# A change to a kernel

A Trainium2 kernel in raw Bass. Each change is traced through the code before it is run; then its result is given, and at the end why.

## The inputs

From the reference program:

~~~python
kernel_name = 'mk_adaln_d1_jaxref_r4_9dfe2f'
~~~

The reference program's inputs, by name, type and shape:

~~~text
L0_attn_x: float32 [4, 512, 512]
L0_attn_wq_down: float32 [512, 192]
L0_attn_wq_up: float32 [192, 2048]
L0_attn_wq_rope: float32 [192, 1024]
L0_attn_wkv_down: float32 [512, 128]
L0_attn_wk_up: float32 [128, 2048]
L0_attn_wv_up: float32 [128, 2048]
L0_attn_wk_rope: float32 [512, 64]
L0_attn_wo: float32 [2048, 512]
L0_ffn_router_w: float32 [16, 512]
L0_ffn_w_gate: float32 [16, 512, 352]
L0_ffn_w_up: float32 [16, 512, 352]
L0_ffn_w_down: float32 [16, 352, 512]
L0_ffn_sh_gate: float32 [512, 1408]
L0_ffn_sh_up: float32 [512, 1408]
L0_ffn_sh_down: float32 [1408, 512]
L0_ffn_sh_gate_w: float32 [512, 1]
L0_c: float32 [4, 512]
L0_wmod: float32 [512, 3072]
~~~

## The kernel

This version passes the check below. Parts that the changes do not touch are left out, as marked.

~~~python
from contextlib import ExitStack
import concourse.bass as bass
from concourse import mybir
F32 = mybir.dt.float32
F32R = mybir.dt.float32r
BF16 = mybir.dt.bfloat16
U32 = mybir.dt.uint32
I32 = mybir.dt.int32
ALU = mybir.AluOpType
ACT = mybir.ActivationFunctionType
AX = mybir.AxisListType
P = 128
B, L, H = 4, 512, 512
NH, HD, RD = 16, 128, 64
QR, KVR = 192, 128
E, TOPK, IM, ISH = 16, 4, 352, 1408
N = B * L
KC = H // P
TT = L // P
NT = N // P
QX = QR - P
SCALE = 1.0 / float(HD + RD) ** 0.5
# ... lines 23 to 25 left out
HG = 4
NG = NH // HG
# ... lines 28 to 30 left out
RW = E + 1
TS = 256
TILES = N * TOPK // TS + E
CHUNKS = TILES * TS // P
IC = [(0, 128), (128, 128), (256, 96)]
NI = len(IC)
WIDTH = [max(256, (i + 1) * P) for i in range(TT)]
def r32(ap):
    return ap.bitcast(F32)
# ... lines 40 to 43 left out
def hold(eng, sem, value, passed):
    eng.wait_ge(sem, value)
    eng.sem_inc(passed, 1)
def setup_block(nc, t, d):
    with ExitStack() as ctx:
        def sb(name, shape, dt=F32):
            return ctx.enter_context(nc.sbuf_tensor(name, shape, dt))
        def sem(name):
            return ctx.enter_context(nc.semaphore(name))
# ... lines 53 to 59 left out
        mod_rows = sb("mod_rows", [B, 4, H])
# ... lines 61 to 72 left out
        ps = ctx.enter_context(nc.psum_tensor("ps_setup", [P, 8, 512], F32))
# ... lines 74 to 80 left out
        wo_loaded = [sem(f"wo_loaded{quarter}") for quarter in range(NG)]
# ... lines 82 to 110 left out
        def load_wo(sp, quarter):
            first = quarter * HG
            sp.dma_start(wo[:, first % (2 * HG):first % (2 * HG) + HG, :],
                         d["wo"].rearrange("(h p) n -> p h n", p=HD)[:, first:first + HG, :]).then_inc(
                wo_loaded[quarter], 16)
        @block.sync
        def _(sp):
            sp.dma_start(c_row[:, :], d["c"]).then_inc(c_loaded, 16)
            sp.dma_start(t["ident"][:, :], d["ident"]).then_inc(consts_loaded, 16)
# ... lines 120 to 127 left out
            for h in range(NH):
# ... lines 129 to 131 left out
                sp.dma_start(r32(d["head_w"][h]), r32(head_w[:, h % 2, :, :].rearrange("p s c -> p (s c)"))).then_inc(
# ... lines 133 to 136 left out
            for par in range(2):
                sp.wait_ge(head_stored[par], 16 * NH // 2)
# ... lines 139 to 157 left out
        def _(act):
# ... lines 159 to 171 left out
            for dst, src, at, width in pieces:
                act.dma_start(down_raw[:, :, dst:dst + width], src[:, :, at:at + width]).then_inc(down_loaded, 16)
            act.dma_start(rw_row[0:E, :], d["router_w"]).then_inc(router_loaded, 16)
            act.dma_start(rw_row[E:RW, :], d["sh_gate_w"].rearrange("n a -> a n")).then_inc(router_loaded, 16)
            for name in ("rope_q", "rope_kc", "rope_ks"):
                act.dma_start(t[name][:, :], d[name]).then_inc(tables_loaded, 16)
            for h in range(NH):
# ... lines 179 to 182 left out
                nc.scalar.activation(head_w[:, h % 2, 2, :], ps[:, M_PS[h % 2], P:2 * P], ACT.Copy).then_inc(m_hi, 1)
                act.wait_ge(o_mm, h + 1)
                nc.scalar.activation(t["wo_hi"][:, h, :], ps[:, O_PS[h % 2], :], ACT.Copy).then_inc(o_hi, 1)
# ... lines 186 to 191 left out
            act.dma_start(d["mod_rows"], mod_rows[:, :, :]).then_inc(gates_stored, 16)
            act.wait_ge(gates_stored, 16)
        def turn(pe, h):
            if h % (NH // 2) == 0:
                pe.wait_ge(up_loaded[h // (NH // 2)], 64)
            if h >= 2:
                pe.wait_ge(turned_copied, h - 1)
            cols = slice(h * HD, (h + 1) * HD)
            bank = T_PS[h % 2]
            ident = t["ident"]
            nc.tensor.transpose(ps[:, bank, 0:P], wq_up[:, cols], ident[:, :])
            nc.tensor.transpose(ps[:, bank, P:P + QX], wq_up1[:, cols], ident[0:QX, 0:QX])
            nc.tensor.transpose(ps[:, bank, P + QX:2 * P], wq_up1[:, cols], ident[0:QX, 0:QX])
            nc.tensor.transpose(ps[:, bank, 2 * P:3 * P], wk_up[:, cols], ident[:, :])
            nc.tensor.transpose(ps[:, bank, 3 * P:4 * P], wv_up[:, cols], ident[:, :]).then_inc(turned, 1)
        @block.tensor
        def _(pe):
# ... lines 209 to 215 left out
            for h in range(NH):
# ... lines 217 to 226 left out
                if h % HG == 0:
                    pe.wait_ge(wo_loaded[h // HG], 16)
# ... lines 229 to 253 left out
        def split_products(dve, h):
            dve.wait_ge(m_hi, h + 1)
            nc.vector.tensor_tensor(head_w[:, h % 2, 1, :], ps[:, M_PS[h % 2], 0:P], r32(head_w[:, h % 2, 0, :]),
                                    ALU.subtract).then_inc(m_lo, 1)
            nc.vector.tensor_tensor(head_w[QX:P, h % 2, 2, :], ps[QX:P, M_PS[h % 2], P:2 * P],
                                    r32(head_w[QX:P, h % 2, 2, :]), ALU.subtract).then_inc(m_lo, 1)
            dve.wait_ge(rope_hi, h + 1)
            for half in range(2):
                out = slice(half * RD, (half + 1) * RD)
                nc.vector.tensor_tensor(head_w[QX:P, h % 2, 5, out], wqr1[QX:P, h * RD:(h + 1) * RD],
                                        r32(head_w[QX:P, h % 2, 5, out]), ALU.subtract).then_inc(rope1_lo, 1)
            dve.wait_ge(o_hi, h + 1)
            nc.vector.tensor_tensor(t["wo_lo"][:, h, :], ps[:, O_PS[h % 2], :], r32(t["wo_hi"][:, h, :]),
                                    ALU.subtract).then_inc(o_lo, 1)
        def take_mod(dve, j):
# ... lines 269 to 275 left out
            if kind < 2:
                nc.vector.tensor_scalar_add(mod_rows[:, 2 + kind, :], ps[0:B, C_PS, :], float(kind)).then_inc(
# ... lines 278 to 281 left out
            nc.vector.scalar_tensor_tensor(gate_abs[:, :], gate_row[:, :], -1.0, gate_row[:, :],
                                           ALU.mult, ALU.max).then_inc(gate_step, 1)
            nc.vector.tensor_scalar(gate_sgn[:, :], gate_row[:, :], 0.0, 2.0, ALU.is_ge,
                                    ALU.mult).then_inc(gate_step, 1)
# ... lines 286 to 288 left out
            nc.vector.scalar_tensor_tensor(mod_rows[:, half, :], gate_sgn[:, :], -1.0, gate_abs[:, :],
                                           ALU.add, ALU.mult).then_inc(gates_ready, 1)
        @block.vector
        def _(dve):
# ... lines 293 to 296 left out
            nc.vector.reciprocal(c_silu[:, :], c_silu[:, :]).then_inc(c_step, 1)
            dve.wait_ge(c_step, 2)
            nc.vector.tensor_tensor(c_silu[:, :], c_row[:, :], c_silu[:, :], ALU.mult).then_inc(c_step, 1)
            dve.wait_ge(consts_loaded, 32)
            nc.vector.tensor_copy(t["mask"][:, :], mask_f[:, :]).then_inc(mask_ready, 1)
            nc.vector.tensor_copy(t["ident_b"][:, :], t["ident"][:, :]).then_inc(mask_ready, 1)
# ... lines 303 to 305 left out
            for h in range(NH):
# ... lines 307 to 314 left out
                if h == NMOD + 1:
                    dve.wait_ge(router_mm, 1)
                    nc.vector.tensor_copy(t["router_T"][:, :, :].rearrange("p k e -> p (k e)"),
                                          ps[:, R_PS, 0:KC * RW]).then_inc(router_ready, 1)
# ... lines 319 to 322 left out
                if 2 <= h <= KC + 1:
                    dve.wait_ge(down_hi, h - 1)
                    nc.vector.tensor_tensor(t["down_lo"][:, h - 2, :], down_raw[:, h - 2, :],
                                            r32(t["down_hi"][:, h - 2, :]), ALU.subtract).then_inc(down_lo, 1)
            split_products(dve, NH - 1)
def attention_block(nc, t, d):
    with ExitStack() as ctx:
        def sb(name, shape, dt=F32):
            return ctx.enter_context(nc.sbuf_tensor(name, shape, dt))
        def sem(name):
            return ctx.enter_context(nc.semaphore(name))
# ... lines 334 to 339 stand in the diff
        stats = sb("stats", [P, TT, 6])
        mv = sb("mv", [P, TT, 2])
        std = sb("std", [P, TT])
        rstd = sb("rstd", [P, TT])
        mod_b = sb("mod_b", [P, 2 * KC])
# ... lines 345 to 349 left out
        kv_hi = sb("kv_hi", [P, L], F32R)
        kv_lo = sb("kv_lo", [P, L], F32R)
        kr_hi = sb("kr_hi", [P, L], F32R)
        kr_lo = sb("kr_lo", [P, L], F32R)
        v_hi = sb("v_hi", [P, TT, KVR], F32R)
# ... lines 355 to 360 stand in the diff
        qr_lo = sb("qr_lo", [P, 2, L], F32R)
        mx = sb("mx", [P, 2, TT])
        nmx = sb("nmx", [P, 2, TT])
        sums = sb("sums", [P, 2, TT])
        rsum = sb("rsum", [P, 2, TT])
        pt_hi = sb("pt_hi", [P, TT, L], F32R)
        pt_lo = sb("pt_lo", [P, TT, L], F32R)
        gated = sb("gated", [P, 2, H])
        ps = ctx.enter_context(nc.psum_tensor("ps_attn", [P, 8, 512], F32))
        QC, QRP, S0, PT, CT = 0, 1, 2, 6, 7
        PROJ = [0, 1, 6, 7, 2]
        x_loaded = sem("x_loaded")
        ga_loaded = sem("ga_loaded")
        head_loaded = [sem(f"head_loaded{par}") for par in range(2)]
        x1_stored = sem("x1_stored")
        h2_stored = sem("h2_stored")
        mod_loaded = sem("mod_loaded")
        scaled_ready = sem("scaled_ready")
# ... lines 379 to 384 stand in the diff
        normed_T = sem("normed_T")
        mod_ready = sem("mod_ready")
        full_ready = sem("full_ready")
        h_hi_ready = sem("h_hi_ready")
        h_lo_ready = sem("h_lo_ready")
        proj_mm = sem("proj_mm")
        lat_hi = sem("lat_hi")
        lat_lo = sem("lat_lo")
        kv_full_ready = sem("kv_full_ready")
        kr_parts = sem("kr_parts")
        kr_full_ready = sem("kr_full_ready")
# ... lines 396 to 402 stand in the diff
        qr_hi_ready = sem("qr_hi_ready")
        qr_lo_ready = sem("qr_lo_ready")
        qc_hi_ready = sem("qc_hi_ready")
        qc_lo_ready = sem("qc_lo_ready")
        scores_mm = sem("scores_mm")
        mx_ready = sem("mx_ready")
        nmx_ready = sem("nmx_ready")
        exp_done = sem("exp_done")
# ... lines 411 to 414 left out
        pt_lo_ready = sem("pt_lo_ready")
        ctx_mm = sem("ctx_mm")
        ctx_hi_ready = sem("ctx_hi_ready")
        ctx_lo_ready = sem("ctx_lo_ready")
        out_mm = sem("out_mm")
        gated_ready = sem("gated_ready")
# ... lines 421 to 427 stand in the diff
                for semaphore in seeded:
                    pool.sem_inc(semaphore, 1)
        def after(eng, semaphore, n):
            eng.wait_ge(semaphore, n + 1)
        block = ctx.enter_context(nc.Block())
        def steps(eng, b, step):
            step(b, 0, 0, first=True)
            with eng.Fori(0, NG - 1) as g:
                for j in range(1, HG + 1):
                    step(b, g * HG + j, j)
            for j in range(1, HG + 1):
                step(b, (NG - 1) * HG + j, j, last=(j >= HG - 1), tail=(j == HG))
        def at_head(b, k):
# ... lines 441 to 470 stand in the diff
                for part, ready, name in ((h_hi, h_hi_ready, "h2_hi"), (h_lo, h_lo_ready, "h2_lo")):
# ... lines 472 to 477 stand in the diff
        def _(pool):
# ... lines 479 to 485 stand in the diff
            def rope_low(b, k, par):
                n = at_head(b, k)
                pool.wait_ge(qr_hi_ready, n + 1)
                nc.gpsimd.tensor_tensor(qr_lo[:, par, :], qr_full[:, :], r32(qr_hi[:, par, :]),
                                        ALU.subtract).then_inc(qr_lo_ready, 1)
# ... lines 491 to 497 stand in the diff
                        nc.gpsimd.tensor_tensor(xt[:, tile, :], xt[:, tile, :], gated[:, tile % 2, :],
                                                ALU.add).then_inc(x_added, 1)
            with pool.Fori(0, B) as b:
                after(pool, h2_stored, b * 48)
                h_lows(b * 2)
                pool.wait_ge(kr_parts, b * 2 + 2)
                nc.gpsimd.tensor_tensor(full[:, 3, :], full[:, 1, :], full[:, 2, :], ALU.add).then_inc(
                    kr_full_ready, 1)
                pool.wait_ge(lat_hi, b * 5 + 5)
                nc.gpsimd.tensor_tensor(kr_lo[:, :], full[:, 3, :], r32(kr_hi[:, :]), ALU.subtract).then_inc(
                    kr_lo_ready, 1)
                rope_low(b, 0, 0)
# ... lines 510 to 523 stand in the diff
            def query_high(b, k, par):
                after(act, qc_mm, at_head(b, k) + 1)
                nc.scalar.activation(qc_hi[:, par, :], ps[:, QC, :], ACT.Copy).then_inc(qc_hi_ready, 1)
            def probs_high(b, k, i):
                done = at_head(b, k) * TT
                act.wait_ge(probs_T, done + (i + 1))
                if i == 0:
                    after(act, ctx_mm, at_head(b, k))
                nc.scalar.activation(pt_hi[:, 0:i + 1, i * P:(i + 1) * P],
                                     ps[:, PT, 0:(i + 1) * P].rearrange("p (k q) -> p k q", q=P),
                                     ACT.Copy).then_inc(pt_hi_ready, 1)
            def exps(b, k, par, i):
                act.wait_ge(nmx_ready, at_head(b, k) * TT + (i + 1))
                nc.scalar.activation(probs[:, par, i, 0:(i + 1) * P], ps[:, S0 + i, 0:(i + 1) * P], ACT.Exp,
                                     bias=nmx[:, par, i:i + 1], scale=SCALE,
                                     accum_out=sums[:, par, i:i + 1]).then_inc(exp_done, 1)
            def step(b, k, j, first=False, last=False, tail=False):
                for i in range(TT):
# ... lines 542 to 545 left out
                    if not tail:
                        exps(b, k, j % 2, i)
                if not first:
                    after(act, ctx_mm, at_head(b, k))
                    if j == 1:
# ... lines 551 to 558 stand in the diff
                act.wait_ge(v_T, b + 1)
                nc.scalar.activation(v_hi[:, :, :].rearrange("p t c -> p (t c)"), ps[:, 3, :], ACT.Copy).then_inc(
                    lat_hi, 1)
                act.wait_ge(kr_full_ready, b + 1)
# ... lines 563 to 578 stand in the diff
                for bank, slot, mm, free in ((QRP, 3, qr_mm, qr_full_ready), (QC, 0, qc_mm, qc_lo_ready)):
                    after(pe, free, n)
                    three(nc, ps[:, bank, :], head_w[:, par, slot, :], head_w[:, par, slot + 1, :], q0_hi[:, :],
                          q0_lo[:, :], True, False)
                    nc.tensor.matmul(ps[:, bank, :], head_w[:, par, slot + 2, :], q1_hi2[:, :], start=False,
# ... lines 584 to 586 left out
            def score(b, k, par, i, first):
                n = at_head(b, k)
                if i == 0:
                    after(pe, qc_lo_ready, n + 1)
                    after(pe, qr_lo_ready, n + 1)
                after(pe, exp_done, n * TT if first else n * TT + (i + 1 - TT))
                out = ps[:, S0 + i, 0:WIDTH[i]]
                q, keys = slice(i * P, (i + 1) * P), slice(0, WIDTH[i])
                three(nc, out, qc_hi[:, par, q], qc_lo[:, par, q], kv_hi[:, keys], kv_lo[:, keys], True, False)
                nc.tensor.matmul(ps[:, S0 + i, i * P:(i + 1) * P], t["ident_b"][:, :], t["mask"][:, :], start=False,
                                 stop=False, skip_group_check=True)
                three(nc, out, qr_hi[:, par, q], qr_lo[:, par, q], kr_hi[:, keys], kr_lo[:, keys], False,
                      True).then_inc(scores_mm, 1)
            def turn_probs(b, k, par, i, after_out=False):
                n = at_head(b, k)
                pe.wait_ge(probs_ready, n * TT + (i + 1))
                after(pe, pt_lo_ready, n * TT + i)
                if after_out:
                    after(pe, gated_ready, n)
                for c in range(i + 1):
                    last = nc.tensor.transpose(ps[:, PT, c * P:(c + 1) * P], probs[:, par, i, c * P:(c + 1) * P],
                                               t["ident"][:, :])
                last.then_inc(probs_T, 1)
            def context(b, k):
# ... lines 611 to 619 left out
                nc.tensor.matmul(ps[:, CT, :], v_lo[:, 0, :], pt_hi[:, 0, :], start=False,
                                 stop=True).then_inc(ctx_mm, 1)
            def project_out(b, k):
                n = at_head(b, k)
                after(pe, ctx_lo_ready, n)
                for tile in range(TT):
                    bank = PT + tile % 2
                    if tile >= 2:
                        after(pe, gated_ready, n - HG + (tile - 1))
                    for j in range(HG):
                        q = slice(tile * P, (tile + 1) * P)
                        head = bass.ds(k + (j - HG), 1) if not isinstance(k, int) else slice(k + j - HG, k + j - HG + 1)
# ... lines 632 to 634 left out
                        last = nc.tensor.matmul(ps[:, bank, :], ctx_lo[:, j, q], w_hi, start=False,
                                                stop=(j == HG - 1))
                    last.then_inc(out_mm, 1)
            def step(b, k, j, first=False, last=False, tail=False):
                for i in range(TT):
# ... lines 640 to 643 left out
                    if not tail:
                        score(b, k, j % 2, i, first)
                if not first:
                    context(b, k - 1)
                if j == HG:
# ... lines 649 to 655 stand in the diff
                    cols = slice(m * P, (m + 1) * P)
                    for c in range(KC):
                        last = three(nc, ps[:, bank, :], t["down_hi"][:, c, cols], t["down_lo"][:, c, cols],
                                     h_hi[:, c, :], h_lo[:, c, :], c == 0, c == KC - 1)
                    last.then_inc(proj_mm, 1)
                pe.wait_ge(kv_full_ready, b + 1)
                for i in range(TT):
                    last = nc.tensor.transpose(ps[:, 3, i * P:(i + 1) * P], full[:, 0, i * P:(i + 1) * P],
                                               t["ident"][:, :])
                last.then_inc(v_T, 1)
                pe.wait_ge(lat_lo, b * 4 + 2)
                queries(b, 0, 0)
# ... lines 668 to 675 stand in the diff
                    for c in range(KC):
                        last = nc.tensor.matmul(ps[:, PT, i * RW:(i + 1) * RW], full[:, c, i * P:(i + 1) * P],
                                                t["router_T"][:, c, :], start=(c == 0), stop=(c == KC - 1))
# ... lines 679 to 704 stand in the diff
                        nc.vector.tensor_copy(full[:, c, :], ps[:, S0 + c, :]).then_inc(full_ready, 1)
# ... lines 706 to 711 stand in the diff
                n = at_head(b, k)
                dve.wait_ge(qr_mm, n + 1)
                after(dve, qr_lo_ready, n)
                nc.vector.tensor_tensor(qr_full[:, :], ps[:, QRP, :], t["rope_q"][:, :], ALU.mult).then_inc(
                    qr_full_ready, 1)
                after(dve, qr_full_ready, n + 1)
                nc.vector.tensor_copy(qr_hi[:, par, :], qr_full[:, :]).then_inc(qr_hi_ready, 1)
                dve.wait_ge(qc_hi_ready, n + 1)
                low(qc_lo[:, par, :], ps[:, QC, :], qc_hi[:, par, :], qc_lo_ready)
            def probs_low(b, k, i):
                dve.wait_ge(pt_hi_ready, at_head(b, k) * TT + (i + 1))
                out = (slice(None), slice(0, i + 1), slice(i * P, (i + 1) * P))
                low(pt_lo[out], ps[:, PT, 0:(i + 1) * P].rearrange("p (k q) -> p k q", q=P), pt_hi[out],
                    pt_lo_ready)
            def maxima(b, k, par, i):
                done = at_head(b, k) * TT
                dve.wait_ge(scores_mm, done + (i + 1))
                nc.vector.reduce_max(mx[:, par, i:i + 1], ps[:, S0 + i, 0:(i + 1) * P], AX.X).then_inc(mx_ready, 1)
                dve.wait_ge(mx_ready, done + (i + 1))
                nc.vector.tensor_scalar(nmx[:, par, i:i + 1], mx[:, par, i:i + 1], -SCALE, None,
                                        ALU.mult).then_inc(nmx_ready, 1)
            def normalize(b, k, par, i):
                done = at_head(b, k) * TT
                after(dve, exp_done, done + (i + 1))
                nc.vector.reciprocal(rsum[:, par, i:i + 1], sums[:, par, i:i + 1]).then_inc(rsum_ready, 1)
                dve.wait_ge(rsum_ready, done + (i + 1))
                nc.vector.tensor_scalar(probs[:, par, i, 0:(i + 1) * P], probs[:, par, i, 0:(i + 1) * P],
                                        rsum[:, par, i:i + 1], None, ALU.mult).then_inc(probs_ready, 1)
            def step(b, k, j, first=False, last=False, tail=False):
                for i in range(TT):
# ... lines 742 to 745 left out
                    if not tail:
# ... lines 747 to 749 left out
                if not tail:
                    normalize(b, k, j % 2, TT - 1)
                if not first:
                    dve.wait_ge(ctx_hi_ready, at_head(b, k))
                    low(ctx_lo[:, j - 1, :], ps[:, CT, :], ctx_hi[:, j - 1, :], ctx_lo_ready)
                if j == HG:
                    for tile in range(TT):
                        done = at_head(b, k) - HG + tile
                        after(dve, out_mm, done + 1)
                        if tile >= 2:
# ... lines 760 to 771 stand in the diff
                low(q1_lo[:, :], ps[0:QX, 1, :], q1_hi2[0:QX, :], lat_lo)
                dve.wait_ge(lat_hi, b * 5 + 3)
                nc.vector.tensor_copy(full[:, 0, :], ps[:, 6, :]).then_inc(kv_full_ready, 1)
                low(kv_lo[:, :], ps[:, 6, :], kv_hi[:, :], lat_lo)
                dve.wait_ge(proj_mm, b * 5 + 5)
                nc.vector.tensor_tensor(full[:, 1, :], ps[:, 7, :], t["rope_kc"][:, :], ALU.mult).then_inc(kr_parts, 1)
                nc.vector.tensor_tensor(full[:, 2, :], ps[:, 2, :], t["rope_ks"][:, :], ALU.mult).then_inc(kr_parts, 1)
                dve.wait_ge(lat_hi, b * 5 + 4)
# ... lines 780 to 792 stand in the diff
            return outer.enter_context(nc.sbuf_tensor(name, shape, dt))
        t = {"logits": sb("logits", [P, NT, RW])}
        with ExitStack() as attn:
# ... lines 796 to 804 stand in the diff
            sa("mod", [P, B, 2 * KC])
            sa("router_T", [P, KC, RW])
            sa("down_hi", [P, KC, DOWN], F32R)
            sa("down_lo", [P, KC, DOWN], F32R)
            sa("wo_hi", [P, NH, H], F32R)
            sa("wo_lo", [P, NH, H], F32R)
# ... lines 811 to 813 left out
def shape_constants():
# ... lines 815 to 818 left out
    return {
        "ident": np.eye(P, dtype=np.float32),
        "expert_ids": np.tile(np.arange(E, dtype=np.float32), (P, 1)),
        "before": np.tile(np.tril(np.ones((E, E), np.float32), -1).reshape(1, -1), (P, 1)),
# ... lines 823 to 828 left out
        "mask": np.triu(np.full((P, P), MASKED, np.float32), 1),
# ... lines 830 to 833 left out
def route_block(nc, t, d):
    with ExitStack() as ctx:
        def sb(name, shape, dt=F32):
            return ctx.enter_context(nc.sbuf_tensor(name, shape, dt))
        def sem(name):
            return ctx.enter_context(nc.semaphore(name))
        expert_ids = sb("expert_ids", [P, E])
        before = sb("before", [P, E, E])
# ... lines 842 to 867 left out
        ps = ctx.enter_context(nc.psum_tensor("ps_route", [P, 2, 512], F32))
# ... lines 869 to 893 left out
        def _(act):
            nc.scalar.activation(t["shared_weight"][:, :], t["logits"][:, :, E], ACT.Exp, scale=-1.0).then_inc(
# ... lines 896 to 906 left out
        def _(dve):
            done = [0]
            def step(ins):
                done[0] += 1
                ins.then_inc(step_done, 1)
                dve.wait_ge(step_done, done[0])
            def wide(ap, n=E):
                return ap.unsqueeze(2).to_broadcast([P, NT, n])
            logits = t["logits"][:, :, 0:E]
            step(nc.vector.tensor_reduce(top_logit[:, :], logits, AX.X, ALU.max))
            nc.vector.tensor_tensor(probs[:, :, :], logits, wide(top_logit[:, :]), ALU.subtract).then_inc(
# ... lines 918 to 940 left out
            nc.vector.tensor_tensor(member[:, :, :], member[:, :, :], chosen[:, 3, :, :], ALU.add).then_inc(
# ... lines 942 to 976 left out
def shared_block(nc, t, d):
    with ExitStack() as ctx:
        def sb(name, shape, dt=F32):
            return ctx.enter_context(nc.sbuf_tensor(name, shape, dt))
        def sem(name):
            return ctx.enter_context(nc.semaphore(name))
        acc = t["acc"]
        h_hi = sb("h2_hi", [P, KC, N], F32R)
        h_lo = sb("h2_lo", [P, KC, N], F32R)
# ... lines 986 to 995 left out
        ps = ctx.enter_context(nc.psum_tensor("ps_shared", [P, 8, 512], F32))
# ... lines 997 to 1011 left out
        def _(sp):
# ... lines 1013 to 1018 left out
            for part, name in ((h_hi, "h2_hi"), (h_lo, "h2_lo")):
                for b in range(B):
                    cols = slice(b * L, (b + 1) * L)
                    sp.dma_start(r32(part[:, :, cols]), r32(d[name][:, :, cols].rearrange("c p n -> p c n"))).then_inc(
# ... lines 1023 to 1026 left out
        def _(pool):
# ... lines 1028 to 1032 left out
            for s in range(NS):
# ... lines 1034 to 1040 left out
                nc.gpsimd.tensor_tensor(dn_lo[:, par, :, :], dn_raw[:, :, :], r32(dn_hi[:, par, :, :]),
                                        ALU.subtract).then_inc(w_lo_ready, 1)
                for tb in range(B):
                    for i, (_, rows) in enumerate(IC):
                        m = (s * B + tb) * NI + i
                        pool.wait_ge(act_hi_ready, m + 1)
                        nc.gpsimd.tensor_tensor(act_lo[0:rows, i, :], act_full[0:rows, m % 2, :],
                                                r32(act_hi[0:rows, i, :]), ALU.subtract).then_inc(act_lo_ready, 1)
# ... lines 1049 to 1052 left out
        def _(act):
            for m in range(NS * B * NI):
                i, (_, rows) = m % NI, IC[m % NI]
                act.wait_ge(up_mm, m + 1)
                nc.scalar.activation(silu[0:rows, m % 2, :], ps[0:rows, 2 * (m % 2), :], ACT.Silu).then_inc(
# ... lines 1058 to 1061 left out
                nc.scalar.activation(act_hi[0:rows, i, :], act_full[0:rows, m % 2, :], ACT.Copy).then_inc(
# ... lines 1063 to 1093 left out
        def _(dve):
            for s in range(NS):
# ... lines 1096 to 1103 left out
                for tb in range(B):
                    for i, (_, rows) in enumerate(IC):
# ... lines 1106 to 1109 left out
                        nc.vector.tensor_tensor(act_full[0:rows, m % 2, :], silu[0:rows, m % 2, :],
                                                ps[0:rows, 2 * (m % 2) + 1, :], ALU.mult).then_inc(act_full_ready, 1)
                    for i in range(TT):
                        tile = tb * TT + i
                        done = s * B * TT + tile
                        dve.wait_ge(down_mm, done + 1)
                        weight = t["shared_weight"][:, tile:tile + 1]
                        if s == 0:
                            nc.vector.tensor_scalar(acc[:, tile, :], ps[:, Y + i, :], weight, None,
                                                    ALU.mult).then_inc(y_added, 1)
                        else:
                            dve.wait_ge(y_added, done - B * TT + 1)
                            nc.vector.scalar_tensor_tensor(acc[:, tile, :], ps[:, Y + i, :], weight, acc[:, tile, :],
                                                           ALU.mult, ALU.add).then_inc(y_added, 1)
def routed_block(nc, t, d):
    with ExitStack() as ctx:
        def sb(name, shape, dt=F32):
            return ctx.enter_context(nc.sbuf_tensor(name, shape, dt))
        def sem(name):
            return ctx.enter_context(nc.semaphore(name))
        S = TS // P
        table = sb("table_in", [P, 2 * CHUNKS], I32)
        ident = sb("ident_moe", [P, P])
# ... lines 1133 to 1135 left out
        h_hi = sb("h_tile_hi", [P, KC, TS], F32R)
        h_lo = sb("h_tile_lo", [P, KC, TS], F32R)
# ... lines 1138 to 1148 left out
        ps = ctx.enter_context(nc.psum_tensor("ps_routed", [P, 8, 512], F32))
# ... lines 1150 to 1161 left out
        h_hi_ready = sem("h_tile_hi_ready")
        h_lo_ready = sem("h_tile_lo_ready")
# ... lines 1164 to 1170 left out
        passed = {name: sem(f"passed2_{name}") for name in ("sp", "pool")}
        seeded = (gu_lo_ready, dn_lo_ready, turned, h_lo_ready, act_full_ready, act_lo_ready, down_mm,
                  y_ready, *y_stored)
        with nc.Block() as seeds:
            @seeds.gpsimd
            def _(pool):
                for semaphore in seeded:
                    pool.sem_inc(semaphore, 2)
        def after(eng, semaphore, n):
            eng.wait_ge(semaphore, n + 2)
# ... lines 1181 to 1190 left out
        def _(sp):
            sp.dma_start(table[:, :], d["table"].rearrange("(p c) a -> p (c a)", p=P)).then_inc(table_loaded, 16)
            sp.dma_start(ident[:, :], d["ident"]).then_inc(table_loaded, 16)
# ... lines 1194 to 1204 left out
        def _(pool):
            def gather(j, par):
# ... lines 1207 to 1212 left out
                for s in range(S):
                    nc.gpsimd.indirect_dma_start(
                        rows_in[:, par, s, :], None, d["h2_rows"],
                        bass.IndirectOffsetOnAxis(ap=index[:, par, 2 * s:2 * s + 1], axis=0)).then_inc(gathered[par], 16)
            def gu_low(j, par, c):
                pool.wait_ge(gu_hi_ready, j * KC + (c + 1))
                ins = nc.gpsimd.tensor_tensor(gu_lo[:, par, c, :], gu_raw[:, par, c, :], r32(gu_hi[:, par, c, :]),
                                              ALU.subtract)
                if c == KC - 1:
                    ins.then_inc(gu_lo_ready, 1)
            def act_low(j, i):
                rows = IC[i][1]
                pool.wait_ge(act_hi_ready, j * NI + (i + 1))
                nc.gpsimd.tensor_tensor(act_lo[0:rows, i, :], act_full[0:rows, i, :], r32(act_hi[0:rows, i, :]),
                                        ALU.subtract).then_inc(act_lo_ready, 1)
# ... lines 1228 to 1242 left out
        def _(act):
            def h_high(j):
                for half in range(2):
                    act.wait_ge(turned, j + (1 + 2))
                    nc.scalar.activation(h_hi[:, 2 * half:2 * half + 2, :].rearrange("p c n -> p (c n)"),
                                         ps[:, T + half, :], ACT.Copy).then_inc(h_hi_ready, 1)
            def body(j, par, ending=False, last=False):
                for i, (_, rows) in enumerate(IC):
                    act.wait_ge(up_mm, j * NI + (i + 1))
                    nc.scalar.activation(silu[0:rows, i % 2, :], ps[0:rows, U + i, 0:TS], ACT.Silu).then_inc(
                        silu_ready, 1)
                    act.wait_ge(act_full_ready, j * NI + (i + 1 + 2))
                    nc.scalar.activation(act_hi[0:rows, i, :], act_full[0:rows, i, :], ACT.Copy).then_inc(
# ... lines 1256 to 1275 left out
        def _(pe):
            def turn(j, par):
                pe.wait_ge(gathered[par], of_parity(j, par, 16 * S))
                after(pe, h_lo_ready, (j - 1) * 2 + 2)
                for c in range(KC):
                    for s in range(S):
                        at = (c % 2) * TS + s * P
                        last = nc.tensor.transpose(ps[:, T + c // 2, at:at + P],
                                                   rows_in[:, par, s, c * P:(c + 1) * P], ident[:, :])
                last.then_inc(turned, 1)
# ... lines 1286 to 1311 left out
        def _(dve):
# ... lines 1313 to 1317 left out
            def dn_low(j, par):
                dve.wait_ge(dn_hi_ready, j + 1)
                nc.vector.tensor_tensor(dn_lo[:, par, :, :], dn_raw[:, par, :, :], r32(dn_hi[:, par, :, :]),
                                        ALU.subtract).then_inc(dn_lo_ready, 1)
            def h_low(j):
                for half in range(2):
                    dve.wait_ge(h_hi_ready, j * 2 + (half + 1))
                    out = (slice(None), slice(2 * half, 2 * half + 2))
                    nc.vector.tensor_tensor(h_lo[out].rearrange("p c n -> p (c n)"), ps[:, T + half, :],
                                            r32(h_hi[out].rearrange("p c n -> p (c n)")),
                                            ALU.subtract).then_inc(h_lo_ready, 1)
            def activate(j, i):
                rows = IC[i][1]
                dve.wait_ge(silu_ready, j * NI + (i + 1))
                after(dve, act_lo_ready, (j - 1) * NI + (i + 1)) if not isinstance(j, int) or j else None
                nc.vector.tensor_tensor(act_full[0:rows, i, :], silu[0:rows, i % 2, :], ps[0:rows, U + i, TS:2 * TS],
                                        ALU.mult).then_inc(act_full_ready, 1)
# ... lines 1335 to 1358 left out
def combine_block(nc, t, d):
    with ExitStack() as ctx:
        def sb(name, shape, dt=F32):
            return ctx.enter_context(nc.sbuf_tensor(name, shape, dt))
        def sem(name):
            return ctx.enter_context(nc.semaphore(name))
        R = 4
# ... lines 1366 to 1377 left out
        def _(sp):
            for b in range(B):
                sp.dma_start(gb[:, b, :], d["mod_rows"][b:b + 1, 1, :].to_broadcast([P, H])).then_inc(loaded[b], 16)
# ... lines 1381 to 1386 left out
        def _(pool):
            for i in range(NT):
                if i >= R:
                    pool.wait_ge(summed, 5 * (i - R) + 3)
                for k in range(TOPK):
                    nc.gpsimd.indirect_dma_start(
                        yk[:, i % R, k, :], None, d["y"],
                        bass.IndirectOffsetOnAxis(ap=t["slot"][:, i, k:k + 1], axis=0)).then_inc(y_in[i % R], 16)
# ... lines 1395 to 1413 left out
        def sb(name, shape, dt=F32):
            t[name] = ctx.enter_context(nc.sbuf_tensor(name, shape, dt))
# ... lines 1416 to 1467 left out
~~~

## The check

Each version is built for the chip and then run in the instruction-level simulator with its race detector on. The run must end, and the outputs must be finite and agree with the reference within bounds. A version can fail by a data race, a semaphore race, a deadlock, NaN or inf, wrong values, a read of memory that it has not written, or a refusal by the build. The simulator fills memory that was never written with NaN and refuses most reads of bytes that still belong to an earlier tile. The race detector takes semaphore waits and drains, with what follows from them, as order. Queue order serves between TensorE's matmuls and transposes, except in the row-tile case below; on another engine it does not order a compute instruction's write after an earlier compute instruction's read, whatever the distance. It also counts as data races, when nothing orders them, two engines on one PSUM bank and 32-partition quadrant, reads included; two matmuls from different row tiles of one tiling mode into one bank and quadrant; and two Pool instructions in which different Q7 cores both read or both write the same 16 partitions, the cores being counted from each operand's start partition. A wait on an engine's compute instruction covers its earlier compute instructions. Most reads of SBUF or PSUM bytes last written under another tensor's name are refused, padding included.

## Change 1, to the kernel above

~~~diff
--- before.py
+++ after.py
@@ -334,6 +334,7 @@
         xt = sb("xt", [P, TT, H])
         probs = sb("probs", [P, 2, TT, L])
         normed, full = probs[:, 1, :, :], probs[:, 0, :, :]
+        xn = sb("xn", [P, TT, H])
         ctx_hi = sb("ctx_hi", [P, HG, L], F32R)
         ctx_lo = sb("ctx_lo", [P, HG, L], F32R)
         h_hi, h_lo = ctx_hi, ctx_lo
@@ -355,6 +356,7 @@
         v_lo = sb("v_lo", [P, TT, KVR], F32R)
         head_w = sb("head_w_in", [P, 2, SLOTS, P], F32R)
         qc_hi = sb("qc_hi", [P, 2, L], F32R)
+        mod2 = r32(qc_hi[:, :, :])
         qc_lo = sb("qc_lo", [P, 2, L], F32R)
         qr_full = sb("qr_full", [P, L])
         qr_hi = sb("qr_hi", [P, 2, L], F32R)
@@ -379,6 +381,7 @@
         rows_ready = sem("rows_ready")
         stats_ready = sem("stats_ready")
         mv_ready = sem("mv_ready")
+        xn_loaded = sem("xn_loaded")
         std_ready = sem("std_ready")
         rstd_ready = sem("rstd_ready")
         normed_ready = sem("normed_ready")
@@ -396,7 +399,7 @@
         kr_lo_ready = sem("kr_lo_ready")
         v_T = sem("v_T")
         zeros_ready = sem("zeros_ready")
-        passed = {name: sem(f"passed_{name}") for name in ("sp", "pool", "dve")}
+        passed = {name: sem(f"passed_{name}") for name in ("sp", "pool", "dve", "act")}
         qr_mm = sem("qr_mm")
         qc_mm = sem("qc_mm")
         qr_full_ready = sem("qr_full_ready")
@@ -421,7 +424,7 @@
         x_added = sem("x_added")
         logits_mm = sem("logits_mm")
         logits_ready = sem("logits_ready")
-        seeded = (x1_stored, normed_ready, gated_ready, qc_mm, h2_stored, qr_full_ready, qc_lo_ready, exp_done, pt_lo_ready, ctx_lo_ready, logits_ready, h_lo_ready, qr_lo_ready, ctx_mm, out_mm)
+        seeded = (x1_stored, gated_ready, qc_mm, h2_stored, qr_full_ready, qc_lo_ready, exp_done, pt_lo_ready, ctx_lo_ready, logits_ready, logits_mm, h_lo_ready, qr_lo_ready, ctx_mm, out_mm)
         with nc.Block() as seeds:
             @seeds.gpsimd
             def _(pool):
@@ -441,30 +444,33 @@
             return b * NH + k
         @block.sync
         def _(sp):
-            with sp.Fori(0, B) as b:
-                hold(sp, x1_stored, 1 + b * 16, passed["sp"])
-                hold(sp, normed_ready, 1 + b * (2 * TT), passed["sp"])
-                sp.dma_start(xt[:, :, :], d["x"][bass.ds(b, 1)].rearrange("a (t p) n -> p (a t) n", p=P)).then_inc(
-                    x_loaded, 16)
+            def batch(b, last=False):
                 hold(sp, gated_ready, 1 + b * (NG * TT), passed["sp"])
                 sp.dma_start(ga_b[:, :], d["mod_rows"][bass.ds(b, 1), 0, :].to_broadcast([P, H])).then_inc(ga_loaded, 16)
                 for h in range(2):
                     hold(sp, qc_mm, 1 + at_head(b, 0), passed["sp"])
                     sp.dma_start(r32(head_w[:, h, :, :].rearrange("p s c -> p (s c)")),
                                  r32(d["head_w"][h])).then_inc(head_loaded[h], 16)
+                hold(sp, x1_stored, 1 + b * 16, passed["sp"])
+                sp.dma_start(xt[:, :, :], d["x"][bass.ds(b, 1)].rearrange("a (t p) n -> p (a t) n", p=P)).then_inc(
+                    x_loaded, 16)
                 with sp.Fori(1, NH // 2) as pair:
                     for h in range(2):
                         hold(sp, qc_mm, 1 + at_head(b, pair * 2 + (h - 1)), passed["sp"])
                         sp.dma_start(r32(head_w[:, h, :, :].rearrange("p s c -> p (s c)")),
                                      r32(d["head_w"][bass.ds(pair * 2 + h, 1)].rearrange("a p s -> (a p) s"))
                                      ).then_inc(head_loaded[h], 16)
+                if not last:
+                    hold(sp, normed_T, b * (2 * KC) + KC, passed["sp"])
+                    sp.dma_start(xn[:, :, :], d["x"][bass.ds(b + 1, 1)].rearrange("a (t p) n -> p (a t) n", p=P)
+                                 ).then_inc(xn_loaded, 16)
+                hold(sp, scores_mm, b * (NH * TT) + NH * TT, passed["sp"])
+                for row in range(2):
+                    sp.dma_start(mod2[:, row, :], d["mod_rows"][bass.ds(b, 1), 2 + row, :].to_broadcast([P, H])
+                                 ).then_inc(mod_loaded, 16)
                 hold(sp, x_added, b * (NG * TT) + NG * TT, passed["sp"])
                 sp.dma_start(d["x1"][bass.ds(b, 1)].rearrange("a (t p) n -> p (a t) n", p=P),
                              xt[:, :, :]).then_inc(x1_stored, 16)
-                sp.dma_start(gated[:, 0, :], d["mod_rows"][bass.ds(b, 1), 2, :].to_broadcast([P, H])).then_inc(
-                    mod_loaded, 16)
-                sp.dma_start(gated[:, 1, :], d["mod_rows"][bass.ds(b, 1), 3, :].to_broadcast([P, H])).then_inc(
-                    mod_loaded, 16)
                 hold(sp, rows_ready, b * TT + TT, passed["sp"])
                 sp.dma_start(d["h2_rows"][bass.ds(b * L, L)].rearrange("(t p) n -> p t n", p=P),
                              normed[:, :, :]).then_inc(h2_stored, 16)
@@ -472,6 +478,10 @@
                     hold(sp, ready, (ready is h_lo_ready) + b * (2 * KC) + 2 * KC, passed["sp"])
                     sp.dma_start(r32(d[name][:, :, bass.ds(b * L, L)].rearrange("c p n -> p c n")),
                                  r32(part[:, :, :])).then_inc(h2_stored, 16)
+            sp.dma_start(xn[:, :, :], d["x"][0].rearrange("(t p) n -> p t n", p=P)).then_inc(xn_loaded, 16)
+            with sp.Fori(0, B - 1) as b:
+                batch(b)
+            batch(B - 1, last=True)
             after(sp, x1_stored, 16 * B)
             after(sp, h2_stored, 48 * B)
         @block.gpsimd
@@ -479,7 +489,7 @@
             nc.gpsimd.memset(r32(pt_hi[:, TT - 1, (TT - 2) * P:(TT - 1) * P]), 0.0).then_inc(zeros_ready, 1)
             nc.gpsimd.memset(r32(pt_lo[:, TT - 1, (TT - 2) * P:(TT - 1) * P]), 0.0).then_inc(zeros_ready, 1)
             def h_lows(r):
-                for c in range(KC):
+                for c in range(1, KC, 2):
                     pool.wait_ge(h_hi_ready, r * KC + (c + 1))
                     nc.gpsimd.tensor_tensor(h_lo[:, c, :], full[:, c, :], r32(h_hi[:, c, :]),
                                             ALU.subtract).then_inc(h_lo_ready, 1)
@@ -491,7 +501,7 @@
             def step(b, k, j, first=False, last=False, tail=False):
                 if not last:
                     rope_low(b, k + 1, (j + 1) % 2)
-                if j == HG:
+                if j == HG and not tail:
                     for tile in range(TT):
                         done = at_head(b, k) - HG + tile
                         after(pool, gated_ready, done + 1)
@@ -510,14 +520,17 @@
                 steps(pool, b, step)
                 for i in range(TT):
                     pool.wait_ge(scaled_ready, b * TT + (i + 1))
-                    nc.gpsimd.tensor_tensor(normed[:, i, :], normed[:, i, :], gated[:, 0, :], ALU.add).then_inc(
+                    nc.gpsimd.tensor_tensor(normed[:, i, :], normed[:, i, :], mod2[:, 0, :], ALU.add).then_inc(
                         rows_ready, 1)
                 h_lows(b * 2 + 1)
         @block.scalar
         def _(act):
-            def norm(r):
-                act.wait_ge(mv_ready, r * TT + TT)
-                nc.scalar.activation(std[:, :], mv[:, :, 1], ACT.Sqrt, bias=t["eps"][:, :]).then_inc(std_ready, 1)
+            def deviations(r):
+                for i in range(TT):
+                    act.wait_ge(mv_ready, r * TT + (i + 1))
+                    nc.scalar.activation(std[:, i:i + 1], mv[:, i, 1:2], ACT.Sqrt, bias=t["eps"][:, :]).then_inc(
+                        std_ready, 1)
+            def h_highs(r):
                 for c in range(KC):
                     act.wait_ge(full_ready, r * KC + (c + 1))
                     nc.scalar.activation(h_hi[:, c, :], full[:, c, :], ACT.Copy).then_inc(h_hi_ready, 1)
@@ -551,8 +564,9 @@
                         after(act, out_mm, at_head(b, k) - 1)
                     nc.scalar.activation(ctx_hi[:, j - 1, :], ps[:, CT, :], ACT.Copy).then_inc(ctx_hi_ready, 1)
             with act.Fori(0, B) as b:
+                deviations(b * 2)
                 after(act, h2_stored, b * 48)
-                norm(b * 2)
+                h_highs(b * 2)
                 for m, (out, bank) in enumerate(((q0_hi[:, :], 0), (q1_hi2[:, :], 1), (kv_hi[:, :], 6))):
                     act.wait_ge(proj_mm, b * 5 + (m + 1))
                     nc.scalar.activation(out, ps[:, bank, :], ACT.Copy).then_inc(lat_hi, 1)
@@ -563,16 +577,19 @@
                 nc.scalar.activation(kr_hi[:, :], full[:, 3, :], ACT.Copy).then_inc(lat_hi, 1)
                 query_high(b, 0, 0)
                 steps(act, b, step)
-                norm(b * 2 + 1)
+                deviations(b * 2 + 1)
+                h_highs(b * 2 + 1)
+                hold(act, logits_mm, 1 + b + 1, passed["act"])
+                nc.scalar.activation(t["logits"][:, bass.ds(b * TT, TT), :].rearrange("p t e -> p (t e)"),
+                                     ps[:, PT, 0:TT * RW], ACT.Copy).then_inc(logits_ready, 1)
         @block.tensor
         def _(pe):
-            def turn_normed(r):
-                after(pe, normed_ready, r * TT + TT)
+            def turn(rows, i):
                 for c in range(KC):
-                    for i in range(TT):
-                        last = nc.tensor.transpose(ps[:, S0 + c, i * P:(i + 1) * P], normed[:, i, c * P:(c + 1) * P],
-                                                   t["ident"][:, :])
-                    last.then_inc(normed_T, 1)
+                    ins = nc.tensor.transpose(ps[:, S0 + c, i * P:(i + 1) * P], rows[:, i, c * P:(c + 1) * P],
+                                              t["ident"][:, :])
+                    if i == TT - 1:
+                        ins.then_inc(normed_T, 1)
             def queries(b, k, par):
                 n = at_head(b, k)
                 pe.wait_ge(head_loaded[par], n * 8 + (16 - 8 * par))
@@ -649,7 +666,9 @@
                     project_out(b, k)
             pe.wait_ge(zeros_ready, 2)
             with pe.Fori(0, B) as b:
-                turn_normed(b * 2)
+                for i in range(TT):
+                    pe.wait_ge(normed_ready, b * (2 * TT) + (i + 1))
+                    turn(xn, i)
                 after(pe, h_lo_ready, b * (2 * KC) + KC)
                 after(pe, logits_ready, b)
                 for m, bank in enumerate(PROJ):
@@ -668,8 +687,9 @@
                 pe.wait_ge(lat_lo, b * 4 + 4)
                 pe.wait_ge(kr_lo_ready, b + 1)
                 steps(pe, b, step)
-                pe.wait_ge(rows_ready, b * TT + TT)
-                turn_normed(b * 2 + 1)
+                for i in range(TT):
+                    pe.wait_ge(rows_ready, b * TT + (i + 1))
+                    turn(normed, i)
                 pe.wait_ge(full_ready, b * (2 * KC) + 2 * KC)
                 after(pe, gated_ready, b * (NG * TT) + NG * TT)
                 for i in range(TT):
@@ -679,26 +699,22 @@
                 last.then_inc(logits_mm, 1)
         @block.vector
         def _(dve):
-            def norm(b, r, second):
-                for i in range(TT):
-                    nc.vector.bn_stats(stats[:, i, :], xt[:, i, :]).then_inc(stats_ready, 1)
-                for i in range(TT):
-                    hold(dve, stats_ready, r * TT + (i + 1), passed["dve"])
-                    nc.vector.bn_aggr(mv[:, i, :], stats[:, i, :]).then_inc(mv_ready, 1)
-                dve.wait_ge(std_ready, r + 1)
-                nc.vector.reciprocal(rstd[:, :], std[:, :]).then_inc(rstd_ready, 1)
-                dve.wait_ge(rstd_ready, r + 1)
-                dve.wait_ge(mv_ready, r * TT + TT)
-                for i in range(TT):
-                    nc.vector.tensor_scalar(normed[:, i, :], xt[:, i, :], mv[:, i, 0:1], rstd[:, i:i + 1],
-                                            ALU.subtract, ALU.mult).then_inc(normed_ready, 1)
+            def statistics(src, n, i):
+                nc.vector.bn_stats(stats[:, i, :], src[:, i, :]).then_inc(stats_ready, 1)
+                hold(dve, stats_ready, n + (i + 1), passed["dve"])
+                nc.vector.bn_aggr(mv[:, i, :], stats[:, i, :]).then_inc(mv_ready, 1)
+            def normalize_rows(out, src, n, i):
+                dve.wait_ge(std_ready, n + (i + 1))
+                nc.vector.reciprocal(rstd[:, i:i + 1], std[:, i:i + 1]).then_inc(rstd_ready, 1)
+                dve.wait_ge(rstd_ready, n + (i + 1))
+                nc.vector.tensor_scalar(out[:, i, :], src[:, i, :], mv[:, i, 0:1], rstd[:, i:i + 1],
+                                        ALU.subtract, ALU.mult).then_inc(normed_ready, 1)
+            def h_low(r, c):
+                dve.wait_ge(h_hi_ready, r * KC + (c + 1))
+                nc.vector.tensor_tensor(h_lo[:, c, :], full[:, c, :], r32(h_hi[:, c, :]), ALU.subtract).then_inc(
+                    h_lo_ready, 1)
+            def take_turned(r, second):
                 after(dve, h_lo_ready, r * KC)
-                if second:
-                    dve.wait_ge(mod_loaded, b * 32 + 32)
-                    for i in range(TT):
-                        dve.wait_ge(normed_ready, r * TT + (i + 1 + 1))
-                        nc.vector.tensor_tensor(normed[:, i, :], normed[:, i, :], gated[:, 1, :], ALU.mult).then_inc(
-                            scaled_ready, 1)
                 for c in range(KC):
                     dve.wait_ge(normed_T, r * KC + (c + 1))
                     if second:
@@ -706,6 +722,21 @@
                     else:
                         nc.vector.tensor_scalar(full[:, c, :], ps[:, S0 + c, :], mod_b[:, KC + c:KC + c + 1],
                                                 mod_b[:, c:c + 1], ALU.mult, ALU.add).then_inc(full_ready, 1)
+                    if c % 2 == 1:
+                        h_low(r, c - 1)
+            def finish_rows(b, tile):
+                n, done = (b * 2 + 1) * TT, (b * NH + NH) - HG + tile
+                after(dve, gated_ready, done + 1)
+                nc.vector.tensor_tensor(xt[:, tile, :], xt[:, tile, :], gated[:, tile % 2, :], ALU.add).then_inc(
+                    x_added, 1)
+                dve.wait_ge(x_added, done + 1)
+                statistics(xt, n, tile)
+                normalize_rows(normed, xt, n, tile)
+                if tile == 0:
+                    dve.wait_ge(mod_loaded, b * 32 + 32)
+                dve.wait_ge(normed_ready, n + (tile + 1))
+                nc.vector.tensor_tensor(normed[:, tile, :], normed[:, tile, :], mod2[:, 1, :], ALU.mult).then_inc(
+                    scaled_ready, 1)
             def low(out, bank, hi, ready):
                 nc.vector.tensor_tensor(out, bank, r32(hi), ALU.subtract).then_inc(ready, 1)
             def query_rope(b, k, par):
@@ -760,12 +791,20 @@
                             dve.wait_ge(x_added, done - 1)
                         nc.vector.tensor_tensor(gated[:, tile % 2, :], ps[:, PT + tile % 2, :], ga_b[:, :],
                                                 ALU.mult).then_inc(gated_ready, 1)
+                        if tail:
+                            finish_rows(b, tile)
             with dve.Fori(0, B) as b:
                 nc.vector.tensor_copy(mod_b[:, :], t["mod"][:, bass.ds(b, 1), :].rearrange("p a k -> p (a k)")
                                       ).then_inc(mod_ready, 1)
                 dve.wait_ge(mod_ready, b + 1)
-                dve.wait_ge(x_loaded, b * 16 + 16)
-                norm(b, b * 2, False)
+                dve.wait_ge(xn_loaded, b * 16 + 16)
+                for i in range(TT):
+                    statistics(xn, b * (2 * TT), i)
+                for i in range(TT):
+                    normalize_rows(xn, xn, b * (2 * TT), i)
+                after(dve, logits_mm, b)
+                after(dve, h2_stored, b * 48)
+                take_turned(b * 2, False)
                 dve.wait_ge(lat_hi, b * 5 + 1)
                 low(q0_lo[:, :], ps[:, 0, :], q0_hi[:, :], lat_lo)
                 dve.wait_ge(lat_hi, b * 5 + 2)
@@ -780,13 +819,10 @@
                 low(v_lo[:, :, :].rearrange("p t c -> p (t c)"), ps[:, 3, :], v_hi[:, :, :].rearrange("p t c -> p (t c)"),
                     lat_lo)
                 dve.wait_ge(ga_loaded, b * 16 + 16)
+                dve.wait_ge(x_loaded, b * 16 + 16)
                 query_rope(b, 0, 0)
                 steps(dve, b, step)
-                dve.wait_ge(x_added, b * (NG * TT) + NG * TT)
-                norm(b, b * 2 + 1, True)
-                dve.wait_ge(logits_mm, b + 1)
-                nc.vector.tensor_copy(t["logits"][:, bass.ds(b * TT, TT), :].rearrange("p t e -> p (t e)"),
-                                      ps[:, PT, 0:TT * RW]).then_inc(logits_ready, 1)
+                take_turned(b * 2 + 1, True)
 def block_kernel(nc, d):
     with ExitStack() as outer:
         def sb(name, shape, dt=F32):
@@ -796,9 +832,9 @@
             def sa(name, shape, dt=F32):
                 t[name] = attn.enter_context(nc.sbuf_tensor(name, shape, dt))
             sa("ident", [P, P])
+            sa("eps", [P, 1])
             sa("ident_b", [P, P], BF16)
             sa("mask", [P, P], BF16)
-            sa("eps", [P, 1])
             sa("rope_q", [P, L])
             sa("rope_kc", [P, L])
             sa("rope_ks", [P, L])
~~~

### Trace

1. The diff, in order.
- New `xn` [P, TT, H] fp32.
- `mod2` aliases `qc_hi` as fp32.
- New semaphore `xn_loaded` and `passed["act"]`.
- `seeded` loses `normed_ready` and gains `logits_mm`.
- SP: the body becomes `batch(b, last)`. The `xt` load moves later, an `xn` prefetch is added, and mod rows 2 and 3 go to `mod2` after `scores_mm`.
- Pool: `h_lows` takes odd c only, adds nothing at the tail, and reads `mod2[:, 0]`.
- ACT: per-tile `deviations`, then `h_highs`; it also copies logits from bank PT.
- PE: `turn(rows, i)` works tile by tile into banks 2 to 5.
- DVE: `statistics`, `normalize_rows`, `take_turned`, and `finish_rows` at the tail.
- `eps` is allocated earlier.

2. Space. `xn` adds 8192 bytes per partition.
- Long-lived: logits 1088, ident 512, eps 4, ident_b and mask 512, rope tables 6144, mod 128, router_T 272, down pair 20480 (DOWN = 640 from five 128-column chunks), wo pair 65536. Sum 94676.
- Attention: xt 8192, probs 16384, xn 8192, ctx pair 16384, small statistics 192, kv/kr 8192, v pair 4096, head_w 6144 (six slots), qc pair 8192, qr_full 2048, qr pair 8192, maxima and sums 128, pt pair 16384, gated 4096. Sum 106816.
- Lines 345 to 349 are left out; the names used elsewhere are q0_hi, q0_lo, q1_hi2, q1_lo and ga_b, five rows of 2048 = 10240.
- Total 211732. The Trainium skill's SBUF page puts usable space near 208 KiB, 212992. About 1260 bytes remain, and rounding small tensors to 32 bytes costs under 100. It fits, narrowly, given that reading of the hidden lines.

3. Seed counts.
- `logits_mm` starts at 1. ACT holds on `1 + b + 1`, and DVE uses `after(dve, logits_mm, b)`, which is b+1. At b=0 DVE passes at once; at b=3 it needs three PE increments.
- `normed_ready` starts at 0. PE waits for `b * (2 * TT) + (i + 1)`, and DVE for `n + (tile + 1)` with n=(2b+1)*4. Eight increments per batch match. No printed line still uses it as seeded.

4. First norm, b=0. SP loads `xn`, and DVE waits for 16.
- `bn_stats` i, wait for `stats_ready` i+1, `bn_aggr` i. ACT waits for `mv_ready` i+1 and writes `std[:, i:i+1]`. DVE waits for `std_ready`, takes the reciprocal, waits for `rstd_ready`, and scales `xn` in place.
- Is `mv[:, i]` rewritten in the next round under a pending read by `tensor_scalar`? The next `bn_aggr` waits on a newer `bn_stats`, and that wait covers earlier DVE instructions. ACT's read is covered by `std_ready`.
- `stats` and `rstd` close the same way: DVE passes `std_ready` between the uses, which follows `mv_ready`.

5. Who overwrites `xn`? SP holds `normed_T` at `b * (2 * KC) + KC`. The increments come at i=3, one per c, so the fourth is the last transpose. At b=1 the value is 12. Could a thirteenth have come already? Round two needs `mod2`, which SP loads only afterwards. The last batch skips the load, so b+1 never reaches 4.

6. `mod2` over `qc_hi`.
- The write follows `scores_mm` b*64+64, all 16*4 score groups of the batch. PE read `qc_hi` in those, and DVE's read of it preceded `qc_lo_ready`, on which `score` waits.
- DVE reads row 1 after `mod_loaded` b*32+32, the full count of both DMAs. Pool reads row 0 after `scaled_ready`, which follows that wait.
- Next overwrite: `query_high(b+1, 0, 0)` on ACT, past `after(act, h2_stored, b * 48)`. SP issues those stores only after `rows_ready` 4. Ordered.

7. `x_added` now has two incrementers. In the tail k=16, done = 16b+12+tile, and DVE waits for `x_added` done+1. Could Pool still owe some of its twelve?
- Pool adds at k=12. At k=13 it runs `rope_low(14)`, then at k=14 `rope_low(15)`.
- DVE's `query_rope` for head 15 has `after(dve, qr_lo_ready, n)` with n=16b+15, so it waits for head 14's `rope_low`, which follows Pool's adds. Its call lies in left-out lines 742 to 745, but head 15 needs it before its scores.
- So the value is exactly 16b+12 before DVE's first increment. The same chain orders DVE's `xt[:, 0]` and `gated` accesses against Pool. Tile 2's `gated` write waits for done-1 = 16b+13, tile 0's add.

8. `xt` traffic. The load for b+1 holds `x1_stored`. Does it also wait for DVE's last read in `normalize_rows`? SP already passed `rows_ready` of batch b, which follows `scaled_ready` of tile 3 and hence that read. DVE's `x_loaded` wait precedes `query_rope(b, 0, 0)`, so Pool's adds, gated by `gated_ready`, are after the load.

9. `normed` is `probs[:, 1]`, the buffer of head 15 (j=3). `finish_rows` writes it only after `out_mm`, which PE reaches after head 15's `turn_probs` and `context`. `full` is `probs[:, 0]`, head 14's, finished earlier. In batch b+1, `take_turned` writes `full` only after `logits_mm` and `h2_stored`, so the router matmuls and both lows have finished reading.

10. `h_lo` from two engines. Pool takes c=1,3 and DVE c=0,2: four per round. DVE writes full 0 and full 1, then waits for `h_hi_ready` r*4+1. ACT needs only full 0, so there is no cycle.
- PE waits for all four (b*8+4+1), and SP for all eight. Since each needs the complete sum and no later round can start, no alternate increment can satisfy a wait.
- `h_lo` is `ctx_lo`. Round two follows `normed_T`, hence `project_out`. Round one on DVE follows `h2_stored`.

11. PSUM.
- PE's first-round transposes use banks 2 to 5. DVE's last reads there are covered: `mod_ready` is waited on before the new norm. ACT's exps and DVE's maxima end before `std_ready` of the tail.
- In `take_turned`, DVE reads bank S0+c after the c increment while PE writes only higher banks.
- ACT's logits copy reads bank 6. PE's next use is behind `after(pe, logits_ready, b)`, and the earlier `gated` reads are behind `gated_ready`. ScalarE may read PSUM and write fp32 SBUF.

12. Deadlock check at the tail. DVE writes gated 0, then waits on ACT's `std_ready` and SP's `mod_loaded`. ACT reaches `deviations` after `ctx_hi`, which DVE has already taken. SP needs `scores_mm` only. PE waits for gated 0 before tile 2. Pool waits for `scaled_ready` and nothing waits back on it. At b=3, SP runs the same lines with integers, and the slices stay in range.

13. Weighing. No fault found. The riskiest access is DVE's `xt` add in `finish_rows` beside Pool's earlier adds; `after(dve, qr_lo_ready, n)` closes it. The remaining doubt is the narrow space total with five hidden allocations. The forecast is a pass.

Verdict before the run: it passes the check (chance of passing: 83 in 100).

### Result

The version passed the check.

## Why change 1 passed

A near version failed with a data race:

~~~text
PsumBankConflict: PSUM bank conflict (core 0): Activation READ(ps_attn) and the earlier DVE READ(ps_attn) both use PSUM bank 2, partitions 0-31, and nothing orders them: the earlier instruction is DVE instruction #581 and engine Activation is only synchronized with DVE instructions through #580.
Prior Instruction I-3657 : DVE TensorCopy wait:S[normed_T]>=R[DVE_tmp_3586] out=[dt.float32@probs_set:[[4096, 128], [1, 512]]] in=[dt.float32@ps_attn_set+1024:[[4096, 128], [1, 512]]]  update:S[full_ready]++1
[cut]
~~~

From that version to this one:

~~~diff
--- before.py
+++ after.py
@@ -531,9 +531,8 @@
                     nc.scalar.activation(std[:, i:i + 1], mv[:, i, 1:2], ACT.Sqrt, bias=t["eps"][:, :]).then_inc(
                         std_ready, 1)
-            def h_highs(r, second):
+            def h_highs(r):
                 for c in range(KC):
-                    act.wait_ge(normed_T if second else full_ready, r * KC + (c + 1))
-                    nc.scalar.activation(h_hi[:, c, :], ps[:, S0 + c, :] if second else full[:, c, :],
-                                         ACT.Copy).then_inc(h_hi_ready, 1)
+                    act.wait_ge(full_ready, r * KC + (c + 1))
+                    nc.scalar.activation(h_hi[:, c, :], full[:, c, :], ACT.Copy).then_inc(h_hi_ready, 1)
             def query_high(b, k, par):
                 after(act, qc_mm, at_head(b, k) + 1)
@@ -568,5 +567,5 @@
                 deviations(b * 2)
                 after(act, h2_stored, b * 48)
-                h_highs(b * 2, False)
+                h_highs(b * 2)
                 for m, (out, bank) in enumerate(((q0_hi[:, :], 0), (q1_hi2[:, :], 1), (kv_hi[:, :], 6))):
                     act.wait_ge(proj_mm, b * 5 + (m + 1))
@@ -580,5 +579,5 @@
                 steps(act, b, step)
                 deviations(b * 2 + 1)
-                h_highs(b * 2 + 1, True)
+                h_highs(b * 2 + 1)
                 hold(act, logits_mm, 1 + b + 1, passed["act"])
                 nc.scalar.activation(t["logits"][:, bass.ds(b * TT, TT), :].rearrange("p t e -> p (t e)"),
@@ -699,5 +698,4 @@
                                                 t["router_T"][:, c, :], start=(c == 0), stop=(c == KC - 1))
                 last.then_inc(logits_mm, 1)
-                pe.wait_ge(h_hi_ready, b * (2 * KC) + 2 * KC)
         @block.vector
         def _(dve):
~~~

The place most easily broken is the second `take_turned`, where the transposed rows sit in PSUM banks `S0 + c` and two engines need them. DVE waits on `normed_T` and copies a bank with `tensor_copy(full[:, c, :], ps[:, S0 + c, :])`, incrementing `full_ready`. ACT's `h_highs` waits on `full_ready` and reads `full[:, c, :]`, which is SBUF, so ACT does not read that bank in this stage.

The near version's second `h_highs` waited on `normed_T`, as DVE did, and read `ps[:, S0 + c, :]` itself. Both reads were released by the same PE increment. The message shows exactly this: ACT read bank 2 beside DVE's TensorCopy #581, while ACT was synchronized with DVE only through #580. The removed `pe.wait_ge(h_hi_ready, ...)` could order PE after ACT, but not ACT against DVE.

The deciding rule is that two engines on one bank and 32-partition quadrant conflict, two reads included. The check and the message state it. The Trainium skill's PSUM page agrees, having measured ScalarE-read with VectorE-read raising `PSUM_COLLISION` on trn2. This kernel on a chip: not run.

The trace in hindsight. The forecast was right. Step 11 comes nearest, stating that DVE reads each bank after its increment while PE writes only higher ones. It never names ACT as a possible second reader; step 10 touches the closing line only in passing ("ACT needs only full 0").

Step 12 is false in "nothing waits back on it": PE and SP wait on Pool's `rows_ready`, and DVE, PE and SP on `h_lo_ready`. No cycle follows, because DVE's tail waits on neither.

Step 2 rested on five hidden rows and an assumed six slots; its sums recount to 94676, 106816 and 211732, and the build settles that space suffices. Step 7 leaned on the unseen lines 742 to 745; the pass supports its order.

To carry over. When a stage is re-split between ACT and DVE, list every engine that reads each PSUM bank: a shared wait on PE's increment does not order two readers against each other, whereas reading the SBUF copy behind its own semaphore removes the conflict.
